# A change to a kernel

A Trainium2 kernel in Tile for eight cores. Each change is traced through the code before it is run; then its result is given, and at the end why.

## The inputs

From the reference program:

~~~python
kernel_name = 'mk_cond_seq_d1_seqx_r2_a3c5b6'
~~~

The reference program's inputs, by name, type and shape, before any split over the cores:

~~~text
x: bfloat16 [2, 2048, 576]
cond_1152: bfloat16 [2, 576]
L0_cond_w_mod: bfloat16 [576, 3456]
L0_cond_b_mod: bfloat16 [3456]
L0_cond_w_qkv: bfloat16 [576, 1728]
L0_cond_b_qkv: bfloat16 [1728]
L0_cond_g_q: bfloat16 [36]
L0_cond_g_k: bfloat16 [36]
L0_cond_w_proj: bfloat16 [576, 576]
L0_cond_b_proj: bfloat16 [576]
L0_cond_w1: bfloat16 [576, 2304]
L0_cond_b1: bfloat16 [2304]
L0_cond_w2: bfloat16 [2304, 576]
L0_cond_b2: bfloat16 [576]
~~~

## The kernel

This version passes the check below. Parts that the changes do not touch are left out, as marked.

~~~python
import concourse.bass as bass
import concourse.tile as tile
from concourse import mybir
from concourse.kernels.custom_comms import mesh
from concourse.masks import make_identity
BF = mybir.dt.bfloat16
F32 = mybir.dt.float32
AF = mybir.ActivationFunctionType
ALU = mybir.AluOpType
AX = mybir.AxisListType
GROUP = [list(range(8))]
EPS = 1e-6
H = 576
NT = 16
NS = 9
LIMIT = 70.0
def input_shard_spec():
    return {}
def kernel(tc, ins, outs):
    nc = tc.nc
    x = ins["x"]
    cond = ins["cond_1152"]
# ... lines 23 to 26 left out
    w1, b1 = ins["L0_cond_w1"], ins["L0_cond_b1"]
# ... lines 28 to 35 left out
    cst = es.enter_context(tc.sbuf_pool(name="cst", bufs=1))
    wk = es.enter_context(tc.sbuf_pool(name="wk", bufs=2))
    pp1 = es.enter_context(tc.sbuf_pool(name="pp1", bufs=1))
    ov = es.enter_context(tc.sbuf_pool(name="ov", bufs=1))
    dr = es.enter_context(tc.tile_pool(name="dr", bufs=2, space=bass.MemoryType.DRAM))
    epool = es.enter_context(tc.sbuf_pool(name="ep", bufs=19))
    ps_s = es.enter_context(tc.psum_pool(name="ps_s", bufs=2))
    ps_av = es.enter_context(tc.psum_pool(name="ps_av", bufs=1))
    ps_bg = es.enter_context(tc.psum_pool(name="ps_bg", bufs=1))
    es.enter_context(tc.manual_schedule(engines={mybir.EngineType.PE, mybir.EngineType.Activation, mybir.EngineType.DVE, mybir.EngineType.Pool}))
    turn = [0]
    def bg_name(nm):
        if nm is None:
            turn[0] ^= 1
            nm = "bgA" if turn[0] else "bgB"
        return nm
    def bg_f32(nm=None):
        return ps_bg.tile([128, 512], F32, name=bg_name(nm))
    def bg_bf(nm=None):
        return ps_bg.tile([128, 1024], BF, name=bg_name(nm))
    nc.scalar.preload_act_table_set("natural_log_exp_and_others")
    c3 = cst.tile([3, H], BF, name="c3")
    nc.sync.dma_start(out=c3[0:2, :], in_=cond[:, :])
    nc.sync.dma_start(out=c3[2:3, :], in_=cond[bass.ds(bq, 1), :])
    wma = ov.tile([128, 5, 2 * H], BF, name="wma", offset=0)
    bmrow = cst.tile([1, 6 * H], BF, name="bmrow")
    nc.gpsimd.dma_start(out=bmrow[:, :], in_=b_mod[:].unsqueeze(0))
    def load_wma(eng, v):
        vs = slice(v * H, v * H + H)
        eng.dma_start(out=wma[:, 0:4, vs], in_=w_mod[0:512, vs].rearrange("(k p) c -> p k c", p=128))
        eng.dma_start(out=wma[0:64, 4, vs], in_=w_mod[512:576, vs])
    load_wma(nc.scalar, 1)
    xt = ov.tile([128, NT, H], BF, name="xt", offset=20736)
    xT = ov.tile([128, 5, 2048], BF, name="xT", offset=43776)
    def load_x(t0, t1):
        nc.sync.dma_start(
            out=xt[:, t0:t1, :],
            in_=x[bass.ds(bq, 1), t0 * 128 : t1 * 128, :].rearrange("o (t p) f -> p (o t) f", p=128),
        )
    def load_xT(a, b):
        for k in range(5):
            f0 = k * 128 if k < 4 else H - 128
            nc.sync.dma_start_transpose(
                out=xT[:, k, a:b], in_=x[bass.ds(bq, 1), a:b, f0 : f0 + 128].rearrange("o t f -> (o t) f")
            )
    wraw = ov.tile([128, 5, 432], BF, name="wraw", offset=11520)
    brow = cst.tile([1, 432], BF, name="brow")
    for part in range(3):
        cs = slice(part * 144, part * 144 + 144)
# ... lines 85 to 97 left out
    gg = cst.tile([128, 2], BF, name="gg")
    nc.gpsimd.memset(gg[:], 1.0)
    ident = cst.tile([128, 128], BF, name="ident")
    make_identity(nc, ident[:])
    ones = cst.tile([128, 128], BF, name="ones")
    nc.gpsimd.memset(ones[:], 1.0)
    mhalf = cst.tile([128, 16], F32, name="mhalf")
    nc.gpsimd.memset(mhalf[:], -0.5)
    vaug = cst.tile([128, NT, 4, 48], BF, name="vaug")
    nc.gpsimd.memset(vaug[:, :, :, 36:48], 1.0)
    qns = []
    for half in range(2):
        nc.gpsimd.dma_start(out=gg[half * 64 : half * 64 + 36, 0:1], in_=g_q[:].unsqueeze(1))
        nc.gpsimd.dma_start(out=gg[half * 64 : half * 64 + 36, 1:2], in_=g_k[:].unsqueeze(1))
    epsv = cst.tile([128, 1], F32, name="epsv")
    nc.gpsimd.memset(epsv[:], EPS)
    eps36 = cst.tile([128, 1], F32, name="eps36")
    nc.gpsimd.memset(eps36[:], 36.0 * EPS)
    grow = cst.tile([1, 2, 36], BF, name="grow")
    nc.gpsimd.dma_start(out=grow[:, 0, :], in_=g_q[:].unsqueeze(0))
    nc.gpsimd.dma_start(out=grow[:, 1, :], in_=g_k[:].unsqueeze(0))
    negm = cst.tile([128, NT, 4], BF, name="negm")
    nc.gpsimd.memset(negm[:], 0.0)
    gvec = cst.tile([128, 1], F32, name="gvec")
    nc.gpsimd.memset(gvec[:], 1.0)
    for i in range(4):
        q = cst.tile([128, 2, 8, 64], BF, name=f"qn{i}")
# ... lines 125 to 127 left out
    def rsqrt(t, src, eps):
        nc.scalar.activation(t, src, AF.Ln, bias=eps[:])
        nc.scalar.activation(t, t, AF.Exp, scale=-0.5)
    KP = [128, 128, 128, 128, 64]
# ... lines 132 to 134 left out
    cT = cst.tile([128, 5, 4], F32, name="cT")
    eT = cst.tile([128, 5, 4], F32, name="eT")
    siluT = cst.tile([128, 5, 4], BF, name="siluT")
    siluM = cst.tile([128, 5, 128], BF, name="siluM")
# ... lines 139 to 143 left out
    nc.vector.reciprocal(out=eT[:], in_=eT[:])
    nc.vector.tensor_tensor(out=siluT[:], in0=cT[:], in1=eT[:], op=ALU.mult)
    gsq = cst.tile([1, 36], F32, name="gsq")
    gmax = cst.tile([1, 1], F32, name="gmax")
    flag = cst.tile([1, 1], mybir.dt.int32, name="flag")
# ... lines 149 to 152 left out
    wc = ov.tile([128, 5, 432], BF, name="wc", offset=15840)
    wmean = cst.tile([128, 5, 8], F32, name="wmean")
# ... lines 155 to 166 left out
    for half in range(2):
        sl = slice(half * 64, half * 64 + 36)
        nc.gpsimd.tensor_tensor(out=gvec[sl], in0=gg[sl, 0:1], in1=gg[sl, 1:2], op=ALU.mult)
        nc.gpsimd.tensor_scalar(out=gvec[sl], in0=gvec[sl], scalar1=6.0, scalar2=None, op0=ALU.mult)
    rst = cst.tile([128, NT], F32, name="rst")
    smv = cst.tile([128, NT, 2], F32, name="smv")
    def stats(t0, t1):
        for t in range(t0, t1):
            st = wk.tile([128, 2, 6], F32, name="st")
            for hf in range(2):
                nc.vector.bn_stats(out=st[:, hf, :], in_=xt[:, t, hf * 288 : hf * 288 + 288])
            nc.vector.bn_aggr(out=smv[:, t, :], in_=st[:, :, :])
    def stats_r(t0, t1):
        rsqrt(rst[:, t0:t1], smv[:, t0:t1, 1], epsv)
    sjunk = cst.tile([128, H], BF, name="sjunk")
    sacc = cst.tile([128, 2, 2], F32, name="sacc")
    def stats_act(t0):
        for i in range(2):
            nc.scalar.activation(sjunk[:], xt[:, t0 + i, :], AF.Copy, accum_out=sacc[:, 0, i : i + 1])
        nc.scalar.activation(sacc[:, 0, :], sacc[:, 0, :], AF.Copy, scale=-1.0 / H)
        for i in range(2):
            nc.scalar.activation(
                sjunk[:], xt[:, t0 + i, :], AF.Square, bias=sacc[:, 0, i : i + 1], accum_out=sacc[:, 1, i : i + 1]
            )
        r = rst[:, t0 : t0 + 2]
        nc.scalar.activation(r, sacc[:, 1, :], AF.Ln, bias=epsv[:], scale=1.0 / H)
        nc.scalar.activation(r, r, AF.Exp, scale=-0.5)
# ... lines 194 to 209 left out
    sc1 = cst.tile([128, 5], F32, name="sc1")
    shb = cst.tile([128, 5], F32, name="shb")
    ssM = cst.tile([128, 2, 5, 128], BF, name="ssM")
# ... lines 213 to 219 left out
    ncs = cst.tile([128, 432], F32, name="ncs")
    nc.vector.tensor_scalar(out=ncs[:], in0=pcs[:, 0:432], scalar1=-1.0 / H, scalar2=None, op0=ALU.mult)
    wq = cst.tile([128, 5, 432], BF, name="wq")
    nc.gpsimd.memset(wq[0:64, 4, :], 0.0)
    wsc = cst.tile([128, 432], F32, name="wsc")
    nc.gpsimd.tensor_scalar(out=wsc[:], in0=wc[:, 3, :], scalar1=sc1[:, 3:4], scalar2=None, op0=ALU.mult)
    nc.gpsimd.tensor_tensor(out=wq[:, 3, :], in0=wsc[:], in1=ncs[:], op=ALU.add)
    def scale_w(s):
        sl = slice(0, 128) if s < 4 else slice(64, 128)
        nc.vector.scalar_tensor_tensor(
            out=wq[sl, s, :], in0=wc[sl, s, :], scalar=sc1[sl, s : s + 1], in1=ncs[sl], op0=ALU.mult, op1=ALU.add
        )
# ... lines 232 to 243 left out
    bias = cst.tile([128, 432], F32, name="bias")
    bmean = cst.tile([128, 8], F32, name="bmean")
    nc.vector.tensor_copy(bias[:], pb[:, 0:432])
    nc.vector.tensor_reduce(
        out=bmean[:], in_=bias[:, 0:288].rearrange("p (h d) -> p h d", d=36), axis=AX.X, op=ALU.add
    )
    nc.vector.tensor_scalar(out=bmean[:], in0=bmean[:], scalar1=-1.0 / 36.0, scalar2=None, op0=ALU.mult)
    nc.vector.tensor_tensor(
        out=bias[:, 0:288].rearrange("p (h d) -> p h d", d=36),
        in0=bias[:, 0:288].rearrange("p (h d) -> p h d", d=36),
        in1=bmean[:].unsqueeze(2).to_broadcast([128, 8, 36]),
        op=ALU.add,
    )
    for b in range(2):
        nc.gpsimd.tensor_copy(
            siluM[:, :, b * 64 : b * 64 + 64], siluT[:, :, b : b + 1].to_broadcast([128, 5, 64])
        )
    qT = cst.tile([128, 2, 2048], BF, name="qT")
    kT = cst.tile([128, 2, 2048], BF, name="kT")
    qks, sss = {}, {}
    def qkv_a(m, us=(0, 1)):
        if m not in qks:
            qks[m] = [wk.tile([128, 2, 288], BF, name="qk", bufs=4), None]
        qk = qks[m][0]
        for u in us:
            t = 2 * m + u
            if m == 0:
                pq = ps_av.tile([128, 512], F32, name="accB" if u else "accA")
            else:
                pq = bg_f32()
            for i, s in enumerate((0, 1, 2, 4, 3)):
                nc.tensor.matmul(
                    pq[:, 0:432],
                    lhsT=xT[:, s, t * 128 : t * 128 + 128],
# ... lines 278 to 281 left out
            nc.vector.scalar_tensor_tensor(
# ... lines 283 to 285 left out
                in1=bias[:, 0:288],
                op0=ALU.mult,
                op1=ALU.add,
            )
            nc.scalar.activation(
                vaug[:, t, :, 0:36],
                pq[:, 288:432].rearrange("p (h d) -> p h d", d=36),
                AF.Copy,
                scale=rst[:, t : t + 1],
            )
        if 1 not in us:
            return
        sq = wk.tile([128, 2, 288], BF, name="sq")
        nc.vector.tensor_tensor(out=sq[:], in0=qk[:], in1=qk[:], op=ALU.mult)
        qks[m][1] = sq
    def qkv_b(m):
        qk, sq = qks[m]
        ss = wk.tile([128, 16], F32, name="ss")
        nc.vector.tensor_reduce(
            out=ss[:], in_=sq[:].rearrange("p u (h d) -> p (u h) d", d=36), axis=AX.X, op=ALU.add
        )
        rsqrt(ss[:], ss[:], eps36)
        sss[m] = ss
    def qkv_c(m):
        qk, sq = qks[m]
        nc.gpsimd.tensor_copy(qns[m % 4][:, :, 0:4, 36], negm[:, 2 * m : 2 * m + 2, :])
        (nc.vector if m < 2 else nc.gpsimd).tensor_tensor(
            out=qns[m % 4][:].rearrange("p u h e -> p (u h) e")[:, :, 0:36],
            in0=qk[:].rearrange("p u (h d) -> p (u h) d", d=36),
            in1=sss[m][:].unsqueeze(2).to_broadcast([128, 16, 36]),
            op=ALU.mult,
        )
    def qkt(m, strided=True):
        qn = qns[m % 4]
        pt = bg_bf()
        for u in range(2):
            for g in range(4):
                nc.tensor.transpose(
                    pt[:, (g * 2 + u) * 128 : (g * 2 + u) * 128 + 128],
                    qn[:, u, 2 * g : 2 * g + 2, :].rearrange("p h e -> p (h e)"),
                    ident[:],
                )
        tok = slice(m * 256, m * 256 + 256)
        nc.vector.tensor_scalar(
            out=qT[:, :, tok]
            if not strided
            else qT[:, :, (m // 2) * 512 : (m // 2) * 512 + 512].rearrange("p g (j i) -> p g j i", j=4)[
                :, :, :, (m % 2) * 64 : (m % 2) * 64 + 64
# ... lines 334 to 338 left out
            scalar2=None,
            op0=ALU.mult,
        )
        nc.scalar.activation(kT[:, :, tok], pt[:, 512:1024].rearrange("p (g t) -> p g t", g=2), AF.Copy)
    w1s = ov.tile([128, 5, 18 * 128], BF, name="w1s", offset=20736)
    w2s = ov.tile([128, 18, H], BF, name="w2s", offset=0)
    wps = cst.tile([72, 8, H], BF, name="wps")
    gm = {}
    def late_loads():
        nc.sync.dma_start(out=wps[:], in_=w_proj[:, :].rearrange("(k p) c -> p k c", p=72))
        nc.sync.dma_start(out=w1s[:, 0:4, :], in_=w1[0:512, :].rearrange("(k p) c -> p k c", p=128))
        nc.sync.dma_start(out=w1s[0:64, 4, :], in_=w1[512:576, :])
        nc.sync.dma_start(out=w1s[64:65, 4, :], in_=b1[:].unsqueeze(0))
    def late_loads2():
        nc.sync.dma_start(out=w2s[:], in_=w2[:, :].rearrange("(k p) c -> p k c", p=128))
    wmb = {}
    def load_mod(v):
        wmb[v] = ov.tile([128, 5, H], BF, name=f"wmb{v}", offset=(0, 5760, 0, 11520)[v - 2])
        nc.sync.dma_start(
            out=wmb[v][:, 0:4, :], in_=w_mod[0:512, v * H : v * H + H].rearrange("(k p) c -> p k c", p=128)
        )
        nc.sync.dma_start(out=wmb[v][0:64, 4, :], in_=w_mod[512:576, v * H : v * H + H])
    def mod_units(v, nm=None):
        gm[v] = cst.tile([128, H], F32, name=f"gm{v}")
        t = gm[v]
        for n in range(2):
            p = bg_f32(nm)
            ns = slice(n * 288, n * 288 + 288)
            for k in range(6):
                nc.tensor.matmul(
                    p[:, 0:288],
                    lhsT=siluM[0 : KP[k], k, :] if k < 5 else ones[0:1, :],
                    rhs=wmb[v][0 : KP[k], k, ns] if k < 5 else bmrow[0:1, v * H + n * 288 : v * H + n * 288 + 288],
                    start=(k == 0),
                    stop=(k == 5),
                )
                if k == 2:
                    yield
            nc.vector.tensor_scalar(
                out=t[:, ns], in0=p[:, 0:288], scalar1=1.0 if v == 4 else 0.0, scalar2=None, op0=ALU.add
            )
            yield
    gbp = cst.tile([128, H], F32, name="gbp")
    gb2 = cst.tile([128, H], F32, name="gb2")
# ... lines 383 to 385 left out
    def load_bias(v, bvec):
        bbs[v] = pp1.tile([128, H], BF, name=f"bb{v}")
        nc.sync.dma_start(out=bbs[v][:], in_=bvec[:].unsqueeze(0).to_broadcast([128, H]))
    def bias_vec(v, dst):
        nc.vector.tensor_tensor(out=dst[:], in0=bbs[v][:], in1=gm[v][:], op=ALU.mult)
    def emit_s(c, pair, kt):
        S = ps_s.tile([128, 2, 512], F32, name="S")
        for h in range(2):
            sl = slice(h * 64, h * 64 + 64)
            nc.tensor.matmul(
                S[:, h, :],
                lhsT=kT[sl, pair, kt * 128 : kt * 128 + 128],
                rhs=qT[sl, pair, c * 512 : c * 512 + 512],
                start=True,
                stop=True,
            )
        E = epool.tile([128, 2, 512], BF, name="E")
        nc.scalar.activation(E[:], S[:], AF.Exp)
        return E
    acc = {}
    def emit_av(c, pair, kt, E):
        if kt == 0:
            acc[pair] = ps_av.tile([128, 512], F32, name="accB" if pair else "accA")
        a = acc[pair][:, 0:384].rearrange("p (s e) -> p s e", e=48)
        for h in range(2):
            for j in range(4):
                nc.tensor.matmul(
                    a[:, h * 4 + j, :],
                    lhsT=E[:, h, j * 128 : j * 128 + 128],
                    rhs=vaug[:, kt, 2 * pair + h, :],
                    start=(kt == 0 and h == 0 and j == 0),
                    stop=(kt == NT - 1),
                    skip_group_check=True,
                )
    O = {}
    def finish_unit(c, pair):
        if pair == 0:
            O[c] = wk.tile([128, 4, 4, 36], BF, name="O")
        a = acc[pair][:, 0:384].rearrange("p (s e) -> p s e", e=48)
        t = wk.tile([128, 8, 36], F32, name="ot")
        r = wk.tile([128, 8], F32, name="orr")
        nc.vector.reciprocal(out=r[:], in_=a[:, :, 36])
        nc.vector.tensor_tensor(
            out=t[:], in0=a[:, :, 0:36], in1=r[:].unsqueeze(2).to_broadcast([128, 8, 36]), op=ALU.mult
        )
        nc.vector.tensor_tensor(
            out=O[c][:, :, 2 * pair : 2 * pair + 2, :].rearrange("p j h d -> p h j d"),
            in0=t[:].rearrange("p (h j) d -> p h j d", h=2),
            in1=bias[:, 288 + pair * 72 : 288 + pair * 72 + 72]
            .rearrange("p (h d) -> p h d", h=2)
            .unsqueeze(2)
            .to_broadcast([128, 2, 4, 36]),
            op=ALU.add,
        )
    def exchange(c):
        rc = wk.tile([128, 4, 2, 72], BF, name="rc")
        if c == 0:
            nc.gpsimd.tensor_copy(rc[:, 0, 0, 0:20].rearrange("p (k t) -> p k t", k=5), xT[:, :, 511::512])
        mesh.tile_mesh_alltoall_device(
            tc,
            rc[:].rearrange("p j g d -> p (j g d)"),
            O[c][:].rearrange("p j h d -> p (j h d)"),
            "R (S a) f -> S (R a) f",
            replica_groups=GROUP,
        )
        return rc
    def load_res(c):
        xo = wk.tile([128, H], BF, name="xo")
        for b in range(2):
            nc.sync.dma_start(
                out=xo[b * 64 : b * 64 + 64, :],
                in_=x[b, c * 512 : (c + 1) * 512, :]
                .rearrange("(s p) f -> s p f", s=8)[bass.ds(pid, 1)]
                .rearrange("s p f -> (s p) f"),
            )
        xos[c] = xo
    def comp_res(c):
        r = wk.tile([128, H], F32, name="xr")
        nc.vector.tensor_tensor(out=r[:], in0=xos[c][:], in1=gbp[:], op=ALU.add)
        xr[c] = r
    saved = {}
    x2 = cst.tile([128, 5, 128], BF, name="x2T")
    nc.gpsimd.memset(x2[64:65, 4, :], 1.0)
    KX = [128, 128, 128, 128, 65]
    def warm(n):
        S = ps_s.tile([128, 2, 512], F32, name="S")
        for _ in range(n):
            nc.tensor.matmul(S[:, 0, :], lhsT=ones[:], rhs=kT[:, 0, 0:512], start=True, stop=True)
    def mlp2_units(c):
        hT, yb = saved[c]
        zo = pp1.tile([128, H], BF, name="zo")
        z = ov.tile([128, H], F32, name="z", offset=50688)
        for n in range(2):
            ns = slice(n * 288, n * 288 + 288)
            pz = bg_f32("bgA")
            for f in range(18):
                nc.tensor.matmul(
                    pz[:, 0:288], lhsT=hT[:, f, :], rhs=w2s[:, f, ns], start=(f == 0), stop=(f == 17)
                )
                if f % 3 == 2:
                    if f == 17:
                        nc.vector.tensor_tensor(out=z[:, ns], in0=pz[:, 0:288], in1=gm[5][:, ns], op=ALU.mult)
                        nc.gpsimd.tensor_tensor(out=zo[:, ns], in0=z[:, ns], in1=yb[:, ns], op=ALU.add)
                        if n == 1:
                            send_out(c, zo)
                    yield
    def first_fill():
        yield from mod_units(4, "bgA")
        yield from mod_units(3, "bgA")
        yield from mod_units(5, "bgA")
        late_loads2()
    def post(c, rc):
        tail = c == 3
        filler = mlp2_units(c - 1) if c else first_fill()
        def fill(n, dummies=0):
            for _ in range(n):
                next(filler, None)
                if tail and dummies:
                    warm(dummies)
                yield
        if c == 0:
            bias_vec(2, gbp)
        comp_res(c)
        yield from fill(4, 2)
        pt = bg_bf("bgB")
        for j in range(4):
            for g in range(2):
                nc.tensor.transpose(pt[0:72, (g * 4 + j) * 128 : (g * 4 + j) * 128 + 128], rc[:, j, g, :], ident[:])
        oT = pp1.tile([72, 2, 4, 2, 16, 4], BF, name="oT")
        for g in range(2):
            nc.vector.tensor_copy(
                oT[:, g, :, :, :, :].rearrange("p h b a j -> p j b h a"),
                pt[0:72, g * 512 : g * 512 + 512].rearrange("p (j b h a) -> p j b h a", j=4, b=2, h=4),
            )
        yield
        yield from fill(2)
        y = ov.tile([128, H], F32, name="y", offset=43776)
        st = wk.tile([128, 2, 6], F32, name="st2")
        mv = wk.tile([128, 2], F32, name="mv2")
        rs = wk.tile([128, 1], F32, name="rs2")
        for n in range(2):
            pp = bg_f32("bgB")
            ns = slice(n * 288, n * 288 + 288)
            for i in range(8):
                nc.tensor.matmul(
                    pp[:, 0:288],
                    lhsT=oT[:, i % 2, i // 2, :, :, :].rearrange("p b a j -> p (b a j)"),
                    rhs=wps[:, i, ns],
                    start=(i == 0),
                    stop=(i == 7),
                )
                if i in (2, 5):
                    yield
            nc.vector.tensor_tensor(out=y[:, ns], in0=pp[:, 0:288], in1=gm[2][:, ns], op=ALU.mult)
            nc.vector.tensor_tensor(out=y[:, ns], in0=y[:, ns], in1=xr[c][:, ns], op=ALU.add)
            nc.vector.bn_stats(out=st[:, n, :], in_=y[:, ns])
            yield
            if n == 0:
                yield from fill(1)
        nc.vector.bn_aggr(out=mv[:], in_=st[:])
        nc.gpsimd.tensor_scalar(out=rs[:], in0=mv[:, 1:2], scalar1=EPS, scalar2=None, op0=ALU.add)
        nc.gpsimd.tensor_tensor(out=rs[:], in0=rs[:], in1=mhalf[:, 0:1], op=ALU.pow)
        xm = ov.tile([128, H], F32, name="xm", offset=46080)
        xn = pp1.tile([128, H], BF, name="xn")
        nc.vector.scalar_tensor_tensor(
            out=xm[:], in0=y[:], scalar=mv[:, 0:1], in1=gm[4][:], op0=ALU.subtract, op1=ALU.mult
        )
        yield from fill(1, 3)
        nc.vector.scalar_tensor_tensor(
            out=xn[:], in0=xm[:], scalar=rs[:], in1=gm[3][:], op0=ALU.mult, op1=ALU.add
        )
        yield from fill(4, 2)
        if c == 0:
            bias_vec(5, gb2)
        yb = ov.tile([128, H], F32, name="yb", offset=48384)
        nc.gpsimd.tensor_tensor(out=yb[:], in0=y[:], in1=gb2[:], op=ALU.add)
        px = bg_bf("bgB")
        for k in range(5):
            w = 128 if k < 4 else 64
            nc.tensor.transpose(px[0:w, k * 128 : k * 128 + 128], xn[:, k * 128 : k * 128 + w], ident[:])
        nc.vector.tensor_copy(x2[:, 0:4, :].rearrange("p s t -> p (s t)"), px[:, 0:512])
        nc.vector.tensor_copy(x2[0:64, 4, :], px[0:64, 512:640])
        yield
        yield from fill(30)
        hT = ov.tile([128, 18, 128], BF, name="hT", offset=52992)
        saved[c] = (hT, yb)
        if tail:
            mlp_tail(c, hT, yb)
            return
        hu = ov.tile([128, 18, 128], BF, name="hu", offset=57600)
        def gelu_pre(f0, f1):
            h = hT[:, f0:f1, :]
            w = hu[:, f0:f1, :]
            nc.vector.tensor_tensor(out=w, in0=h, in1=h, op=ALU.mult)
            nc.vector.tensor_scalar(
                out=w, in0=w, scalar1=0.7978845608 * 0.044715, scalar2=0.7978845608, op0=ALU.mult, op1=ALU.add
            )
            nc.vector.tensor_tensor(out=w, in0=w, in1=h, op=ALU.mult)
        def gelu_act(f0, f1):
            w = hu[:, f0:f1, :]
            nc.scalar.activation(w, w, AF.Tanh)
        def gelu_post(f0, f1):
            h = hT[:, f0:f1, :]
            w = hu[:, f0:f1, :]
            nc.vector.tensor_scalar(out=w, in0=w, scalar1=0.5, scalar2=0.5, op0=ALU.mult, op1=ALU.add)
            nc.vector.tensor_tensor(out=h, in0=h, in1=w, op=ALU.mult)
        jobs = {}
        for at, fn, f0, f1 in (
            (6, gelu_pre, 0, 8),
            (8, gelu_act, 0, 8),
            (10, gelu_post, 0, 8),
            (9, gelu_pre, 8, 12),
            (11, gelu_act, 8, 12),
            (12, gelu_post, 8, 12),
            (13, gelu_pre, 12, 18),
            (14, gelu_act, 12, 18),
            (16, gelu_post, 12, 18),
        ):
            jobs.setdefault(at, []).append((fn, f0, f1))
        i = 0
        u = 0
        for f in range(18):
            if f % 4 == 0:
                ph = bg_f32("bgB" if f % 8 == 0 else "bgA")
            q = f % 4
            for k in range(5):
                nc.tensor.matmul(
                    ph[:, q * 128 : q * 128 + 128],
                    lhsT=w1s[0 : KX[k], k, f * 128 : f * 128 + 128],
                    rhs=x2[0 : KX[k], k, :],
                    start=(k == 0),
                    stop=(k == 4),
                    skip_group_check=True,
                )
                i += 1
                if f % 4 == 3 and k == 4 or f == 17 and k == 4:
                    f0 = f - q
                    nc.vector.tensor_copy(
                        hT[:, f0 : f + 1, :].rearrange("p f t -> p (f t)"), ph[:, 0 : (q + 1) * 128]
                    )
                if i % 7 == 0 or i == 90:
                    u += 1
                    for fn, f0, f1 in jobs.pop(u, []):
                        fn(f0, f1)
                    if i < 90:
                        yield
        while jobs:
            yield
            u += 1
            for fn, f0, f1 in jobs.pop(u, []):
                fn(f0, f1)
    def mlp_tail(c, hT, yb):
        groups = [(0, 4), (4, 8), (8, 12), (12, 16), (16, 18)]
        def bank(g):
            if g < 2:
                return ps_av.tile([128, 512], F32, name="accB" if g else "accA")
            if g < 4:
                return ps_s.tile([128, 2, 512], F32, name="S")[:, 0, :]
            return bg_f32("bgB")
        for g, (f0, f1) in enumerate(groups):
            ph = bank(g)
            for f in range(f0, f1):
                for k in range(5):
                    nc.tensor.matmul(
                        ph[:, (f - f0) * 128 : (f - f0) * 128 + 128],
                        lhsT=w1s[0 : KX[k], k, f * 128 : f * 128 + 128],
                        rhs=x2[0 : KX[k], k, :],
                        start=(k == 0),
                        stop=(k == 4),
                        skip_group_check=True,
                    )
            nc.scalar.activation(
                hT[:, f0:f1, :].rearrange("p f t -> p (f t)"), ph[:, 0 : (f1 - f0) * 128], AF.Gelu_apprx_tanh
            )
        z = ov.tile([128, H], F32, name="z", offset=50688)
        for n in range(2):
            ns = slice(n * 288, n * 288 + 288)
            pz = bg_f32("bgA") if n == 0 else ps_av.tile([128, 512], F32, name="accA")
            for f in range(18):
                nc.tensor.matmul(
                    pz[:, 0:288], lhsT=hT[:, f, :], rhs=w2s[:, f, ns], start=(f == 0), stop=(f == 17)
                )
            zo = pp1.tile([128, 288], BF, name=f"zt{n}")
            nc.vector.tensor_tensor(out=z[:, ns], in0=pz[:, 0:288], in1=gm[5][:, ns], op=ALU.mult)
            nc.vector.tensor_tensor(out=zo[:], in0=z[:, ns], in1=yb[:, ns], op=ALU.add)
            every = ov.tile([128, 8, 288], BF, name=f"every{n}", offset=20736 + n * 4608)
            mesh.tile_mesh_allgather_device(tc, every[:], zo[:], "R p f -> S p R f", replica_groups=GROUP)
            for b in range(2):
                (nc.scalar if b else nc.sync).dma_start(
                    out=out[b, c * 512 : (c + 1) * 512, ns].rearrange("(s p) f -> p s f", s=8),
                    in_=every[b * 64 : b * 64 + 64, :, :],
                )
    def send_out(c, zo):
        every = dr.tile([8, 128 * H], BF, name="every")
        mesh.tile_mesh_allgather_device(
            tc,
            every[:].rearrange("r (p f) -> (r p) f", f=H),
            zo[:],
            "R p f -> S (R p) f",
            replica_groups=GROUP,
        )
        for b in range(2):
            nc.sync.dma_start(
                out=out[b, c * 512 : (c + 1) * 512, :].rearrange("(s p) f -> s (p f)", s=8),
                in_=every[:, b * 64 * H : (b + 1) * 64 * H],
            )
    def true_max():
# ... lines 693 to 699 left out
        for t in range(NT):
            mx = wk.tile([128, 4, 2], F32, name="mx")
            for h in range(4):
                sl = slice((h % 2) * 64, (h % 2) * 64 + 64)
                for i in range(2):
                    S = ps_s.tile([128, 2, 512], F32, name="S")
                    for j in range(2):
                        nc.tensor.matmul(
                            S[:, j, :],
                            lhsT=qT[sl, h // 2, t * 128 : t * 128 + 128],
                            rhs=kT[sl, h // 2, (2 * i + j) * 512 : (2 * i + j) * 512 + 512],
                            start=True,
                            stop=True,
                        )
                    nc.vector.tensor_reduce(
                        out=mx[:, h, i : i + 1], in_=S[:].rearrange("p j k -> p (j k)"), axis=AX.X, op=ALU.max
                    )
            nc.vector.tensor_tensor(out=mx[:, :, 0], in0=mx[:, :, 0], in1=mx[:, :, 1], op=ALU.max)
            nc.vector.tensor_scalar(out=negm[:, t, :], in0=mx[:, :, 0], scalar1=-1.0, scalar2=None, op0=ALU.mult)
    LAG = 2
    bgq = deque()
    avq = deque()
    held = []
    state = {"n": 0}
    def run_bg():
        while bgq:
            try:
                next(bgq[0])
                return
            except StopIteration:
                bgq.popleft()
    def drain_av(age, limit):
        k = 0
        while avq and k < limit and state["n"] - avq[0][0] >= age:
            _, c, pair, kt, E = avq.popleft()
            emit_av(c, pair, kt, E)
            k += 1
            if kt == NT - 1:
                finish_unit(c, pair)
                if pair == 1:
                    bgq.append(post(c, exchange(c)))
    def step(c, pair, kt, hold=False):
        E = emit_s(c, pair, kt)
        (held if hold else avq).append((state["n"], c, pair, kt, E))
        drain_av(LAG, 4 if len(avq) > 8 else 2)
        run_bg()
        state["n"] += 1
    load_mod(2)
    load_x(8, 12)
# ... lines 749 to 774 left out
    for m in range(1, 8):
# ... lines 776 to 802 left out
        k = 0
        for kt in kts:
            for pair in range(2):
                for job in slots[k]:
                    job()
                k += 1
                step(0, pair, kt, hold=(pair == 1))
    avq.extend(held)
    for c in range(1, 4):
        load_res(c)
        for pair in range(2):
            for kt in range(NT):
                step(c, pair, kt)
    while avq:
        drain_av(0, 100)
    while bgq:
        run_bg()
    es.close()
~~~

## The check

Each version is built for the chip and then run in the instruction-level simulator with its race detector on. The run must end, and the outputs must be finite and agree with the reference within bounds. A version can fail by a data race, a semaphore race, a deadlock, NaN or inf, wrong values, a read of memory that it has not written, or a refusal by the build. The simulator fills memory that was never written with NaN and refuses most reads of bytes that still belong to an earlier tile. Tile gives a tile its slot at its first write; tiles of one tag take their slots in the order in which the code first writes them, while other ready work may be reordered; a deadlock over slots is found when the kernel is built. The race detector takes semaphore waits and drains, with what follows from them, as order. Queue order serves between TensorE's matmuls and transposes, except in the row-tile case below; on another engine it does not order a compute instruction's write after an earlier compute instruction's read, whatever the distance. It also counts as data races, when nothing orders them, two engines on one PSUM bank and 32-partition quadrant, reads included; two matmuls from different row tiles of one tiling mode into one bank and quadrant; and two Pool instructions in which different Q7 cores both read or both write the same 16 partitions, the cores being counted from each operand's start partition. A wait on an engine's compute instruction covers its earlier compute instructions. Most reads of SBUF or PSUM bytes last written under another tensor's name are refused, padding included.

## Change 1, to the kernel above

~~~diff
--- before.py
+++ after.py
@@ -340,15 +340,18 @@
             op0=ALU.mult,
         )
         nc.scalar.activation(kT[:, :, tok], pt[:, 512:1024].rearrange("p (g t) -> p g t", g=2), AF.Copy)
-    w1s = ov.tile([128, 5, 18 * 128], BF, name="w1s", offset=20736)
+    w1s = ov.tile([128, 10, 9 * 128], BF, name="w1s", offset=20736)
     w2s = ov.tile([128, 18, H], BF, name="w2s", offset=0)
     wps = cst.tile([72, 8, H], BF, name="wps")
     gm = {}
     def late_loads():
         nc.sync.dma_start(out=wps[:], in_=w_proj[:, :].rearrange("(k p) c -> p k c", p=72))
-        nc.sync.dma_start(out=w1s[:, 0:4, :], in_=w1[0:512, :].rearrange("(k p) c -> p k c", p=128))
-        nc.sync.dma_start(out=w1s[0:64, 4, :], in_=w1[512:576, :])
-        nc.sync.dma_start(out=w1s[64:65, 4, :], in_=b1[:].unsqueeze(0))
+        nc.gpsimd.memset(w1s[:, 9, :], 0.0)
+        for half in range(2):
+            sl = slice(half * 64, half * 64 + 64)
+            cs = slice(half * 1152, half * 1152 + 1152)
+            nc.sync.dma_start(out=w1s[sl, 0:9, :], in_=w1[:, cs].rearrange("(s p) c -> p s c", p=64))
+            nc.sync.dma_start(out=w1s[half * 64 : half * 64 + 1, 9, :], in_=b1[cs].unsqueeze(0))
     def late_loads2():
         nc.sync.dma_start(out=w2s[:], in_=w2[:, :].rearrange("(k p) c -> p k c", p=128))
     wmb = {}
@@ -405,32 +408,37 @@
     acc = {}
     def emit_av(c, pair, kt, E):
         if kt == 0:
-            acc[pair] = ps_av.tile([128, 512], F32, name="accB" if pair else "accA")
-        a = acc[pair][:, 0:384].rearrange("p (s e) -> p s e", e=48)
+            for key, nm in (("a", "accA"), ("b", "accB")):
+                t = ps_av.tile([128, 512], F32, name=nm)
+                acc[key] = t[:, 0:384].rearrange("p (s e) -> p s e", e=48)
         for h in range(2):
             for j in range(4):
-                nc.tensor.matmul(
-                    a[:, h * 4 + j, :],
-                    lhsT=E[:, h, j * 128 : j * 128 + 128],
-                    rhs=vaug[:, kt, 2 * pair + h, :],
-                    start=(kt == 0 and h == 0 and j == 0),
-                    stop=(kt == NT - 1),
-                    skip_group_check=True,
-                )
+                for half, key in ((0, "a"), (1, "b")):
+                    sl = slice(half * 64, half * 64 + 64)
+                    nc.tensor.matmul(
+                        acc[key][:, h * 4 + j, :],
+                        lhsT=E[sl, h, j * 128 : j * 128 + 128],
+                        rhs=vaug[sl, kt, 2 * pair + h, :],
+                        start=(kt == 0 and h == 0 and j == 0),
+                        stop=(kt == NT - 1),
+                        skip_group_check=True,
+                    )
     O = {}
     def finish_unit(c, pair):
         if pair == 0:
             O[c] = wk.tile([128, 4, 4, 36], BF, name="O")
-        a = acc[pair][:, 0:384].rearrange("p (s e) -> p s e", e=48)
-        t = wk.tile([128, 8, 36], F32, name="ot")
+        t = wk.tile([128, 8, 37], F32, name="ot")
         r = wk.tile([128, 8], F32, name="orr")
-        nc.vector.reciprocal(out=r[:], in_=a[:, :, 36])
-        nc.vector.tensor_tensor(
-            out=t[:], in0=a[:, :, 0:36], in1=r[:].unsqueeze(2).to_broadcast([128, 8, 36]), op=ALU.mult
-        )
-        nc.vector.tensor_tensor(
+        e = nc.vector if pair else nc.gpsimd
+        nc.vector.tensor_copy(t[:], acc["a"][:, :, 0:37])
+        nc.vector.tensor_tensor(out=t[:], in0=t[:], in1=acc["b"][:, :, 0:37], op=ALU.add)
+        nc.vector.reciprocal(out=r[:], in_=t[:, :, 36])
+        e.tensor_tensor(
+            out=t[:, :, 0:36], in0=t[:, :, 0:36], in1=r[:].unsqueeze(2).to_broadcast([128, 8, 36]), op=ALU.mult
+        )
+        e.tensor_tensor(
             out=O[c][:, :, 2 * pair : 2 * pair + 2, :].rearrange("p j h d -> p h j d"),
-            in0=t[:].rearrange("p (h j) d -> p h j d", h=2),
+            in0=t[:, :, 0:36].rearrange("p (h j) d -> p h j d", h=2),
             in1=bias[:, 288 + pair * 72 : 288 + pair * 72 + 72]
             .rearrange("p (h d) -> p h d", h=2)
             .unsqueeze(2)
@@ -464,33 +472,42 @@
         nc.vector.tensor_tensor(out=r[:], in0=xos[c][:], in1=gbp[:], op=ALU.add)
         xr[c] = r
     saved = {}
-    x2 = cst.tile([128, 5, 128], BF, name="x2T")
-    nc.gpsimd.memset(x2[64:65, 4, :], 1.0)
-    KX = [128, 128, 128, 128, 65]
     def warm(n):
         S = ps_s.tile([128, 2, 512], F32, name="S")
         for _ in range(n):
-            nc.tensor.matmul(S[:, 0, :], lhsT=ones[:], rhs=kT[:, 0, 0:512], start=True, stop=True)
+            for u in range(2):
+                sl = slice(u * 64, u * 64 + 64)
+                nc.tensor.matmul(S[:, u, :], lhsT=ones[sl, :], rhs=kT[sl, 0, 0:512], start=True, stop=True)
+    ORDER = [(u, f) for f in range(9) for u in range(2)]
     def mlp2_units(c):
         hT, yb = saved[c]
         zo = pp1.tile([128, H], BF, name="zo")
         z = ov.tile([128, H], F32, name="z", offset=50688)
         for n in range(2):
             ns = slice(n * 288, n * 288 + 288)
-            pz = bg_f32("bgA")
-            for f in range(18):
-                nc.tensor.matmul(
-                    pz[:, 0:288], lhsT=hT[:, f, :], rhs=w2s[:, f, ns], start=(f == 0), stop=(f == 17)
-                )
-                if f % 3 == 2:
-                    if f == 17:
-                        nc.vector.tensor_tensor(out=z[:, ns], in0=pz[:, 0:288], in1=gm[5][:, ns], op=ALU.mult)
-                        nc.gpsimd.tensor_tensor(out=zo[:, ns], in0=z[:, ns], in1=yb[:, ns], op=ALU.add)
-                        if n == 1:
-                            send_out(c, zo)
+            pz = [bg_f32("bgA"), bg_f32("bgB")]
+            for i, (v, f) in enumerate(ORDER):
+                for u in range(2):
+                    sl = slice(u * 64, u * 64 + 64)
+                    nc.tensor.matmul(
+                        pz[u][:, 0:288],
+                        lhsT=hT[sl, v, f, :],
+                        rhs=w2s[sl, v * 9 + f, ns],
+                        start=(i == 0),
+                        stop=(i == 17),
+                    )
+                if i in (3, 7, 11, 14):
                     yield
+            nc.vector.tensor_copy(z[:, ns], pz[0][:, 0:288])
+            nc.vector.tensor_tensor(out=z[:, ns], in0=z[:, ns], in1=pz[1][:, 0:288], op=ALU.add)
+            nc.gpsimd.tensor_tensor(out=z[:, ns], in0=z[:, ns], in1=gm[5][:, ns], op=ALU.mult)
+            nc.gpsimd.tensor_tensor(out=zo[:, ns], in0=z[:, ns], in1=yb[:, ns], op=ALU.add)
+            if n == 1:
+                send_out(c, zo)
+            yield
     def first_fill():
         yield from mod_units(4, "bgA")
+        yield
         yield from mod_units(3, "bgA")
         yield from mod_units(5, "bgA")
         late_loads2()
@@ -505,8 +522,8 @@
                 yield
         if c == 0:
             bias_vec(2, gbp)
+        yield from fill(5, 1)
         comp_res(c)
-        yield from fill(4, 2)
         pt = bg_bf("bgB")
         for j in range(4):
             for g in range(2):
@@ -518,13 +535,13 @@
                 pt[0:72, g * 512 : g * 512 + 512].rearrange("p (j b h a) -> p j b h a", j=4, b=2, h=4),
             )
         yield
-        yield from fill(2)
+        yield
         y = ov.tile([128, H], F32, name="y", offset=43776)
         st = wk.tile([128, 2, 6], F32, name="st2")
         mv = wk.tile([128, 2], F32, name="mv2")
         rs = wk.tile([128, 1], F32, name="rs2")
         for n in range(2):
-            pp = bg_f32("bgB")
+            pp = bg_f32("bgB" if n else "bgA")
             ns = slice(n * 288, n * 288 + 288)
             for i in range(8):
                 nc.tensor.matmul(
@@ -534,139 +551,155 @@
                     start=(i == 0),
                     stop=(i == 7),
                 )
-                if i in (2, 5):
+                if i == 3:
                     yield
             nc.vector.tensor_tensor(out=y[:, ns], in0=pp[:, 0:288], in1=gm[2][:, ns], op=ALU.mult)
             nc.vector.tensor_tensor(out=y[:, ns], in0=y[:, ns], in1=xr[c][:, ns], op=ALU.add)
             nc.vector.bn_stats(out=st[:, n, :], in_=y[:, ns])
             yield
-            if n == 0:
-                yield from fill(1)
         nc.vector.bn_aggr(out=mv[:], in_=st[:])
         nc.gpsimd.tensor_scalar(out=rs[:], in0=mv[:, 1:2], scalar1=EPS, scalar2=None, op0=ALU.add)
         nc.gpsimd.tensor_tensor(out=rs[:], in0=rs[:], in1=mhalf[:, 0:1], op=ALU.pow)
         xm = ov.tile([128, H], F32, name="xm", offset=46080)
-        xn = pp1.tile([128, H], BF, name="xn")
+        xn = ov.tile([128, 9, 2, 64], BF, name="xn", offset=62208)
         nc.vector.scalar_tensor_tensor(
             out=xm[:], in0=y[:], scalar=mv[:, 0:1], in1=gm[4][:], op0=ALU.subtract, op1=ALU.mult
         )
-        yield from fill(1, 3)
+        yield from fill(1, 2)
         nc.vector.scalar_tensor_tensor(
-            out=xn[:], in0=xm[:], scalar=rs[:], in1=gm[3][:], op0=ALU.mult, op1=ALU.add
-        )
-        yield from fill(4, 2)
+            out=xn[:, :, 0, :],
+            in0=xm[:].rearrange("p (s e) -> p s e", e=64),
+            scalar=rs[:],
+            in1=gm[3][:].rearrange("p (s e) -> p s e", e=64),
+            op0=ALU.mult,
+            op1=ALU.add,
+        )
+        nc.vector.tensor_copy(xn[:, :, 1, :], xn[:, :, 0, :])
+        yield from fill(4, 1)
         if c == 0:
+            yield from filler
             bias_vec(5, gb2)
         yb = ov.tile([128, H], F32, name="yb", offset=48384)
         nc.gpsimd.tensor_tensor(out=yb[:], in0=y[:], in1=gb2[:], op=ALU.add)
-        px = bg_bf("bgB")
-        for k in range(5):
-            w = 128 if k < 4 else 64
-            nc.tensor.transpose(px[0:w, k * 128 : k * 128 + 128], xn[:, k * 128 : k * 128 + w], ident[:])
-        nc.vector.tensor_copy(x2[:, 0:4, :].rearrange("p s t -> p (s t)"), px[:, 0:512])
-        nc.vector.tensor_copy(x2[0:64, 4, :], px[0:64, 512:640])
-        yield
-        yield from fill(30)
-        hT = ov.tile([128, 18, 128], BF, name="hT", offset=52992)
+        x2 = pp1.tile([128, NS, 128], BF, name="x2T")
+        for lo, hi in ((0, 5), (5, 9)):
+            px = bg_bf("bgB" if lo else "bgA")
+            for s in range(lo, hi):
+                nc.tensor.transpose(
+                    px[:, (s - lo) * 128 : (s - lo) * 128 + 128],
+                    xn[:, s, :, :].rearrange("p u e -> p (u e)"),
+                    ident[:],
+                )
+            nc.vector.tensor_copy(x2[:, lo:hi, :].rearrange("p s t -> p (s t)"), px[:, 0 : (hi - lo) * 128])
+            if not tail:
+                yield
+        hT = ov.tile([128, 2, 9, 128], BF, name="hT", offset=52992)
         saved[c] = (hT, yb)
         if tail:
-            mlp_tail(c, hT, yb)
+            mlp_tail(c, x2, hT, yb)
             return
-        hu = ov.tile([128, 18, 128], BF, name="hu", offset=57600)
+        hu = ov.tile([128, 2, 9, 128], BF, name="hu", offset=57600)
         def gelu_pre(f0, f1):
-            h = hT[:, f0:f1, :]
-            w = hu[:, f0:f1, :]
+            h = hT[:, :, f0:f1, :]
+            w = hu[:, :, f0:f1, :]
             nc.vector.tensor_tensor(out=w, in0=h, in1=h, op=ALU.mult)
             nc.vector.tensor_scalar(
                 out=w, in0=w, scalar1=0.7978845608 * 0.044715, scalar2=0.7978845608, op0=ALU.mult, op1=ALU.add
             )
             nc.vector.tensor_tensor(out=w, in0=w, in1=h, op=ALU.mult)
         def gelu_act(f0, f1):
-            w = hu[:, f0:f1, :]
+            w = hu[:, :, f0:f1, :]
             nc.scalar.activation(w, w, AF.Tanh)
         def gelu_post(f0, f1):
-            h = hT[:, f0:f1, :]
-            w = hu[:, f0:f1, :]
+            h = hT[:, :, f0:f1, :]
+            w = hu[:, :, f0:f1, :]
             nc.vector.tensor_scalar(out=w, in0=w, scalar1=0.5, scalar2=0.5, op0=ALU.mult, op1=ALU.add)
             nc.vector.tensor_tensor(out=h, in0=h, in1=w, op=ALU.mult)
-        jobs = {}
-        for at, fn, f0, f1 in (
-            (6, gelu_pre, 0, 8),
-            (8, gelu_act, 0, 8),
-            (10, gelu_post, 0, 8),
-            (9, gelu_pre, 8, 12),
-            (11, gelu_act, 8, 12),
-            (12, gelu_post, 8, 12),
-            (13, gelu_pre, 12, 18),
-            (14, gelu_act, 12, 18),
-            (16, gelu_post, 12, 18),
-        ):
-            jobs.setdefault(at, []).append((fn, f0, f1))
-        i = 0
-        u = 0
-        for f in range(18):
-            if f % 4 == 0:
-                ph = bg_f32("bgB" if f % 8 == 0 else "bgA")
-            q = f % 4
-            for k in range(5):
-                nc.tensor.matmul(
-                    ph[:, q * 128 : q * 128 + 128],
-                    lhsT=w1s[0 : KX[k], k, f * 128 : f * 128 + 128],
-                    rhs=x2[0 : KX[k], k, :],
-                    start=(k == 0),
-                    stop=(k == 4),
-                    skip_group_check=True,
-                )
-                i += 1
-                if f % 4 == 3 and k == 4 or f == 17 and k == 4:
-                    f0 = f - q
-                    nc.vector.tensor_copy(
-                        hT[:, f0 : f + 1, :].rearrange("p f t -> p (f t)"), ph[:, 0 : (q + 1) * 128]
-                    )
-                if i % 7 == 0 or i == 90:
-                    u += 1
-                    for fn, f0, f1 in jobs.pop(u, []):
-                        fn(f0, f1)
-                    if i < 90:
-                        yield
-        while jobs:
-            yield
-            u += 1
-            for fn, f0, f1 in jobs.pop(u, []):
-                fn(f0, f1)
-    def mlp_tail(c, hT, yb):
-        groups = [(0, 4), (4, 8), (8, 12), (12, 16), (16, 18)]
-        def bank(g):
-            if g < 2:
-                return ps_av.tile([128, 512], F32, name="accB" if g else "accA")
-            if g < 4:
-                return ps_s.tile([128, 2, 512], F32, name="S")[:, 0, :]
-            return bg_f32("bgB")
-        for g, (f0, f1) in enumerate(groups):
-            ph = bank(g)
-            for f in range(f0, f1):
-                for k in range(5):
+        after = {
+            3: [(gelu_pre, 0, 4)],
+            5: [(gelu_act, 0, 4)],
+            6: [(gelu_post, 0, 4)],
+            7: [(gelu_pre, 4, 8)],
+        }
+        for f in range(9):
+            q = f % 2
+            if q == 0:
+                ph = [bg_f32("bgA"), bg_f32("bgB")]
+            for s in range(10):
+                for u in range(2):
+                    sl = slice(u * 64, u * 64 + 64)
                     nc.tensor.matmul(
-                        ph[:, (f - f0) * 128 : (f - f0) * 128 + 128],
-                        lhsT=w1s[0 : KX[k], k, f * 128 : f * 128 + 128],
-                        rhs=x2[0 : KX[k], k, :],
-                        start=(k == 0),
-                        stop=(k == 4),
+                        ph[u][:, q * 128 : q * 128 + 128],
+                        lhsT=w1s[sl, s, f * 128 : f * 128 + 128],
+                        rhs=x2[sl, s, :] if s < 9 else ones[sl, :],
+                        start=(s == 0),
+                        stop=(s == 9),
                         skip_group_check=True,
                     )
-            nc.scalar.activation(
-                hT[:, f0:f1, :].rearrange("p f t -> p (f t)"), ph[:, 0 : (f1 - f0) * 128], AF.Gelu_apprx_tanh
-            )
+            if q or f == 8:
+                for u in range(2):
+                    nc.vector.tensor_copy(
+                        hT[:, u, f - q : f + 1, :].rearrange("p f t -> p (f t)"), ph[u][:, 0 : q * 128 + 128]
+                    )
+            yield
+            for fn, f0, f1 in after.get(f, []):
+                fn(f0, f1)
+            if q:
+                yield
+        gelu_act(4, 8)
+        gelu_pre(8, 9)
+        yield
+        gelu_act(8, 9)
+        gelu_post(4, 8)
+        yield
+        gelu_post(8, 9)
+    def mlp_tail(c, x2, hT, yb):
+        for f0, f1 in ((0, 4), (4, 8), (8, 9)):
+            if f0 < 8:
+                S = ps_s.tile([128, 2, 512], F32, name="S")
+                ph = [S[:, 0, :], S[:, 1, :]]
+            else:
+                ph = [ps_av.tile([128, 512], F32, name=nm) for nm in ("accA", "accB")]
+            for f in range(f0, f1):
+                for s in range(10):
+                    for u in range(2):
+                        sl = slice(u * 64, u * 64 + 64)
+                        nc.tensor.matmul(
+                            ph[u][:, (f - f0) * 128 : (f - f0) * 128 + 128],
+                            lhsT=w1s[sl, s, f * 128 : f * 128 + 128],
+                            rhs=x2[sl, s, :] if s < 9 else ones[sl, :],
+                            start=(s == 0),
+                            stop=(s == 9),
+                            skip_group_check=True,
+                        )
+            for u in range(2):
+                nc.scalar.activation(
+                    hT[:, u, f0:f1, :].rearrange("p f t -> p (f t)"),
+                    ph[u][:, 0 : (f1 - f0) * 128],
+                    AF.Gelu_apprx_tanh,
+                )
         z = ov.tile([128, H], F32, name="z", offset=50688)
         for n in range(2):
             ns = slice(n * 288, n * 288 + 288)
-            pz = bg_f32("bgA") if n == 0 else ps_av.tile([128, 512], F32, name="accA")
-            for f in range(18):
-                nc.tensor.matmul(
-                    pz[:, 0:288], lhsT=hT[:, f, :], rhs=w2s[:, f, ns], start=(f == 0), stop=(f == 17)
-                )
-            zo = pp1.tile([128, 288], BF, name=f"zt{n}")
-            nc.vector.tensor_tensor(out=z[:, ns], in0=pz[:, 0:288], in1=gm[5][:, ns], op=ALU.mult)
+            if n == 0:
+                pz = [bg_f32("bgA"), bg_f32("bgB")]
+            else:
+                S = ps_s.tile([128, 2, 512], F32, name="S")
+                pz = [S[:, 0, :], S[:, 1, :]]
+            for i, (v, f) in enumerate(ORDER):
+                for u in range(2):
+                    sl = slice(u * 64, u * 64 + 64)
+                    nc.tensor.matmul(
+                        pz[u][:, 0:288],
+                        lhsT=hT[sl, v, f, :],
+                        rhs=w2s[sl, v * 9 + f, ns],
+                        start=(i == 0),
+                        stop=(i == 17),
+                    )
+            zo = ov.tile([128, 288], BF, name=f"zt{n}", offset=57600 + n * 576)
+            nc.scalar.activation(z[:, ns], pz[0][:, 0:288], AF.Copy)
+            nc.vector.tensor_tensor(out=z[:, ns], in0=z[:, ns], in1=pz[1][:, 0:288], op=ALU.add)
+            nc.vector.tensor_tensor(out=z[:, ns], in0=z[:, ns], in1=gm[5][:, ns], op=ALU.mult)
             nc.vector.tensor_tensor(out=zo[:], in0=z[:, ns], in1=yb[:, ns], op=ALU.add)
             every = ov.tile([128, 8, 288], BF, name=f"every{n}", offset=20736 + n * 4608)
             mesh.tile_mesh_allgather_device(tc, every[:], zo[:], "R p f -> S p R f", replica_groups=GROUP)
@@ -720,7 +753,7 @@
     bgq = deque()
     avq = deque()
     held = []
-    state = {"n": 0}
+    state = {"n": 0, "hold": 0}
     def run_bg():
         while bgq:
             try:
@@ -730,6 +763,8 @@
                 bgq.popleft()
     def drain_av(age, limit):
         k = 0
+        if state["n"] < state["hold"]:
+            return
         while avq and k < limit and state["n"] - avq[0][0] >= age:
             _, c, pair, kt, E = avq.popleft()
             emit_av(c, pair, kt, E)
@@ -738,6 +773,7 @@
                 finish_unit(c, pair)
                 if pair == 1:
                     bgq.append(post(c, exchange(c)))
+                state["hold"] = state["n"] + 2
     def step(c, pair, kt, hold=False):
         E = emit_s(c, pair, kt)
         (held if hold else avq).append((state["n"], c, pair, kt, E))
@@ -814,6 +850,7 @@
             for kt in range(NT):
                 step(c, pair, kt)
     while avq:
+        state["hold"] = 0
         drain_av(0, 100)
     while bgq:
         run_bg()
~~~

### Trace

1. The hunks, in order.
   - `w1s` becomes `[128, 10, 9*128]` at offset 20736. `late_loads` gains a Pool memset and four SP loads.
   - `emit_av` splits K into two 64-row halves, into `accA` and `accB`, for every unit.
   - `finish_unit` sums the two banks into `ot` `[128, 8, 37]`, on Pool for pair 0 after the reciprocal.
   - The constant `x2` goes; `warm` uses two row halves.
   - `mlp2_units` uses `bgA` and `bgB`, and 10 yields.
   - `first_fill` gains one bare `yield`.
   - `post` gets new `fill` counts, `pp` in `bgA`/`bgB`, `xn` moved to `ov` 62208, a pooled `x2T`, and `hT`/`hu` as `[128, 2, 9, 128]`.
   - `mlp_tail` is reworked, with `zt` in `ov`.
   - `drain_av` gains a hold count.

2. `w1s`. Size is 10*1152*2 = 23040 bytes, against 5*2304*2 = 23040 before. Is every byte that is read also written? Slots 0 to 8 get rows `s*64+p` in both partition halves, with column halves 0 and 1152. Slot 9 is zeroed by `nc.gpsimd.memset(w1s[:, 9, :], 0.0)`, then partitions 0 and 64 take `b1[cs]`. With `ones[sl, :]` as rhs, slot 9 adds the bias once per half. The index agrees with `x2[sl, s, :]`, whose partitions hold features `s*64..` twice. The call site of `late_loads` is not printed, so the place of the memset in Pool's order cannot be tested.

3. `emit_av`. Do two row tiles share a bank? Half 0 writes only `acc["a"]` and half 1 only `acc["b"]`, and the two tiles are separate banks. The Trainium skill's PSUM page says `first_mm` clears the whole bank on the quadrants written; each bank gets one start, at h = 0, j = 0, kt = 0. The other seven slices find clear bits and overwrite. At kt = 15 the last adds land. The two `E` halves cover 128 keys between them. Values agree.

4. `finish_unit`. Each VectorE instruction takes at most one PSUM input: the copy reads bank a, the add reads bank b with `t` from SBUF. The Pool instructions for pair 0 touch `t`, `r`, `O` and `bias`, all SBUF. Column 36 of `t` is written by the copy before the reciprocal reads it. Closed.

5. `mlp2_units` banks. `pz[0]` takes row tile 0 and `pz[1]` row tile 1; `ph` and `warm` keep the same pairing. The operand `hT[sl, v, f, :]` pairs with `w2s[sl, v*9+f]`: hidden chunk v*9+f sits at column `v*1152+f*128`, so 18 steps cover all chunks. Right.

6. Space and overlays. `xn` is 9*2*64*2 = 2304 bytes, 62208 to 64512, 256 past the end of `xT` (43776+20480 = 64256). `pp1` loses 1152 for `xn` and 1152 for the two `zt`, and gains 2304 for `x2T`. `cst` loses 1280 and `ot` adds 32 per buffer. The sum shrinks. `zt` at 57600 lies in the region of `hu`, which the tail never makes.

7. Fill counts for c >= 1. `hT(c)` reuses the bytes of `hT(c-1)`, and `fill(30)` is gone. Does the filler end first? Yields per n: i = 3, 7, 11, 14, plus one after the tail instructions, so 5, and 10 in all. The calls are `fill(5, 1)`, `fill(1, 2)`, `fill(4, 1)`: 10. The tenth `next` runs through `send_out` to the last yield. So `hT`, `yb` and `z` of c-1 have had their last reads emitted. Closed.

8. Fill counts for c = 0, where the filler is `first_fill`. `mod_units` yields at k = 2 and after the `tensor_scalar`, for two n: 4 yields. Calls by number:
   - 1 to 4: `mod_units(4)`; the second half of `gm[4]` is written on call 4.
   - 5: the bare `yield`.
   - 6: `mod_units(3)` makes `gm[3]`, issues k = 0, 1, 2 of n = 0 into `bgA`, and yields.
   - 7: the rest of n = 0, and `gm[3][:, 0:288]` written.
   - 8: n = 1, k = 0 to 2.
   - 9: `gm[3][:, 288:576]` written.

9. Which call precedes each reader in `post(0)`? `fill(5, 1)` gives calls 1 to 5. The old `fill(2)` is now one bare `yield`, and the old `fill(1)` between the two n is removed. `xm` reads `gm[4]`, complete since call 4. Then `yield from fill(1, 2)` makes call 6 only. Next comes the `scalar_tensor_tensor` into `xn[:, :, 0, :]`, with `in1=gm[3][:].rearrange("p (s e) -> p s e", e=64)`: all 576 columns of `gm[3]`. At that point neither `tensor_scalar` into `gm[3]` has been emitted; they come with calls 7 and 9, inside `fill(4, 1)`, after `xn`.

10. Could another line close this? The old counts were 4+2+1+1 = 8 calls, exactly the 4+4 of `mod_units(4)` and `mod_units(3)`. The new count before `xn` is 6. `mod_units(3)` first binds `gm[3]` to its tile on call 6, so an earlier write to another tile would not serve. `yield from filler` for c = 0 stands later, before `bias_vec(5, gb2)`. DVE is under `manual_schedule`, so the read and the later writes, all on DVE, keep program order, and no dependency can move the writes ahead of a read traced first. The read meets bytes of `gm3` that nobody has written.

11. The rest. `bias_vec(5, gb2)` follows the exhausted filler, so `gm[5]` is complete. `pp` in `bgA` precedes call 6, so it does not cut into `mod_units(3)`. In `mlp_tail`, `S[:, 0, :]` and `S[:, 1, :]` keep the row pairing, and `z` sums one PSUM input at a time. The hold resets to 0 in the last `while avq` loop, so that loop ends.

12. Weighing: the read of `gm[3]` in `post(0)` is certain on every schedule and comes before any output of chunk 0. No other printed line fails. The likely report is a read of unwritten bytes; the build might object first to a tile read before its first write, and NaN would follow if the read were let through. The forecast is failure by the unwritten read.

Verdict before the run: it reads memory that it has not written, or goes out of bounds (chance of passing: 4 in 100).

### Result

The version read memory that it had not written, or went out of bounds.

~~~text
concourse.bass_interp.WorkerFailure: Worker process crashed during simulation: 1 (exit code 1), 2 (exit code 1), 3 (exit code 1), 4 (exit code 1), 5 (exit code 1), 6 (exit code 1), 7 (exit code 1), 8 (exit code 1)
Worker 1 raised RuntimeError: Attempt to read data for sbuf tensor gm3_2763 (id: 218) accessed memory that's uninitialized
(The other workers' errors are in this exception's `raised`, and on stderr.)
~~~

## Trying a fix

Steps 8 to 10 found this fault: `gm3_2763` is `gm[3]`, and its unwritten bytes are what `xn` reads after six filler calls instead of nine. Chunk 0 needs three more calls before `xn`; c >= 1 must keep its ten. `gm[4]` and `gm[5]` are complete before their readers.

~~~diff
--- before.py
+++ after.py
@@ -566,5 +566,5 @@
             out=xm[:], in0=y[:], scalar=mv[:, 0:1], in1=gm[4][:], op0=ALU.subtract, op1=ALU.mult
         )
-        yield from fill(1, 2)
+        yield from fill(1 if c else 4, 2)
         nc.vector.scalar_tensor_tensor(
             out=xn[:, :, 0, :],
~~~

Calls 6 to 9 now run back to back, so both halves of gm[3] are written before xn, and nothing takes bgA in between. The next four calls complete gm[5], and `yield from filler` issues late_loads2. Chunk 0 keeps its total of yields, and no tile or byte is added. The remaining risk is a second fault after this read, which the first run never reached; a pass is likely. Chance of passing: 85 in 100.

The patched version passed the check.

The run confirms the count: with calls 6 to 9 ahead of `xn` the check passes (not run on a chip). This cures the fault, since both writes of `gm[3]` now precede the read. It puts three more yields between `xm` and `xn` in chunk 0, but `yield from filler` then has none left, so the total stands. By the code, four calls in place of the bare `yield` before `y` would also serve, for chunk 0 alone (not run): in a later chunk they would stop `mlp2_units` at call 9, before it reads its n = 1 banks, and `pp` would then take `bgA`.

## Why change 1 failed

The deciding rule is in the code: a generator emits its writes only when it is advanced, and Tile can order a read only after writes that come earlier in the program. Before the change, 4+2+1+1 calls covered both `mod_units` runs exactly, with no call to spare. A chip (not run) would be harmed: the same order makes VectorE read whatever bytes SBUF holds, giving wrong `xn`.

The trace in hindsight. The forecast was right. Steps 8 to 10 decided it. Step 12 left open whether the build would object first; the result settles that it did not, and the simulator refused the read. The patched version shows that nothing else in change 1 fails the check, including the place of the `w1s` memset, which step 2 could not test because the call of `late_loads` is left out. The trace named no second fault, and none showed.

To carry over. When a change alters the yields of a filler generator or the fill counts that drain it, recount for each chunk, the first one especially, how many calls precede every reader of what the filler writes.
